# A change to a kernel

A Trainium2 kernel in raw Bass. Each change is traced through the code before it is run; then its result is given, and at the end why.

## The inputs

From the reference program:

~~~python
kernel_name = 'mk_flamingo_gated_d4_seqx_r4_7b1bfe'
~~~

The reference program's inputs, by name, type and shape:

~~~text
x: float32 [4, 512, 256]
ctx_1024: float32 [4, 512, 256]
mask_BxS2_if1: int32 [4, 512]
mask_BxS2_bk0: bool [4, 512]
g_xattn: float32 [4]
g_ffn: float32 [4]
L0_xattn_Wq: float32 [256, 256]
L0_xattn_bq: float32 [256]
L0_xattn_Wk: float32 [256, 256]
L0_xattn_bk: float32 [256]
L0_xattn_Wv: float32 [256, 256]
L0_xattn_bv: float32 [256]
L0_xattn_Wo: float32 [256, 256]
L0_xattn_bo: float32 [256]
L0_ffn_gate_w: float32 [64, 256]
L0_ffn_w_gate: float32 [64, 192, 256]
L0_ffn_w_up: float32 [64, 192, 256]
L0_ffn_w_down: float32 [64, 256, 192]
L1_xattn_igate_w: float32 [4, 768]
L1_xattn_igate_b: float32 [4]
L1_xattn_fgate_w: float32 [4, 768]
L1_xattn_fgate_b: float32 [4]
L1_xattn_out_w: float32 [256]
L1_ffn_w_router: float32 [256]
L1_ffn_W1: float32 [256, 1024]
L1_ffn_b1: float32 [1024]
L1_ffn_W2: float32 [1024, 256]
L1_ffn_b2: float32 [256]
L2_xattn_ln_g: float32 [256]
L2_xattn_ln_b: float32 [256]
L2_xattn_cln_g: float32 [256]
L2_xattn_cln_b: float32 [256]
L2_xattn_Wq: float32 [256, 1024]
L2_xattn_Wkv: float32 [256, 128]
L2_xattn_Wo: float32 [1024, 256]
L2_xattn_Wff1: float32 [256, 2048]
L2_xattn_Wff2: float32 [1024, 256]
L2_ffn_Wp1: float32 [256, 128]
L2_ffn_bp1: float32 [128]
L2_ffn_Wp2: float32 [128, 8]
L2_ffn_bp2: float32 [8]
L2_ffn_W1: float32 [8, 256, 512]
L2_ffn_b1: float32 [8, 512]
L2_ffn_W2: float32 [8, 512, 256]
L2_ffn_b2: float32 [8, 256]
L2_ffn_Wo: float32 [256, 256]
L2_ffn_bo: float32 [256]
L3_xattn_g1: float32 [256]
L3_xattn_b1: float32 [256]
L3_xattn_g2: float32 [256]
L3_xattn_b2: float32 [256]
L3_xattn_Wq: float32 [256, 1024]
L3_xattn_Wkv: float32 [256, 2048]
L3_xattn_Wout: float32 [1024, 256]
L3_ffn_weight: float32 [256, 256]
L3_ffn_bias: float32 [256]
~~~

## The kernel

This version passes the check below. Parts that the changes do not touch are left out, as marked.

~~~python
from contextlib import ExitStack, contextmanager
import concourse.bass as bass
import numpy as np
from concourse import mybir
F32 = mybir.dt.float32
BF16 = mybir.dt.bfloat16
I32 = mybir.dt.int32
U32 = mybir.dt.uint32
ALU = mybir.AluOpType
ACT = mybir.ActivationFunctionType
AX = mybir.AxisListType
P = 128
B, S, D = 4, 512, 256
NT = S // P
DC = D // P
TOK = B * S
BANK = 512
LN_EPS = 1e-5
H0, DK0 = 16, 16
HPAD = 32
QUADS = H0 * HPAD // P
E, TOPK, CAP, INTER = 64, 8, 64, 192
PAIRS = E // 2
IH = INTER // 2
SLOTS = E * CAP
# ... lines 26 to 44 left out
mult, add, subtract = ALU.mult, ALU.add, ALU.subtract
class Chain:
    def __init__(self, eng, sem):
        self.eng, self.sem, self.n = eng, sem, 0
# ... lines 49 to 52 left out
def layernorm_steps(nc, link, src, dst, stats, tiles=NT, twice=False):
    s6, mv, rstd, var, half = (x[:, 0:tiles] for x in stats)
    for t in range(tiles):
        last = nc.vector.bn_stats(s6[:, t, :], src[:, t, :])
# ... lines 57 to 61 left out
        last = nc.vector.bn_aggr(mv[:, t, :], s6[:, t, :])
# ... lines 63 to 65 left out
        for _ in range(RSQRT_STEPS):
# ... lines 67 to 86 left out
        last = nc.vector.tensor_scalar(dst[:, t, :], src[:, t, :], mv[:, t, 0:1], rstd[:, t:t + 1],
                                       subtract, mult)
# ... lines 89 to 92 left out
    for last in layernorm_steps(*args, **kwargs):
# ... lines 94 to 96 left out
    link(nc.vector.tensor_reduce(amax, src, AX.X, ALU.max, apply_absolute_value=True))
# ... lines 98 to 102 left out
        last = nc.vector.tensor_scalar(src[:, t, :], src[:, t, :], amax[:, t:t + 1], ROUND, mult, add)
# ... lines 104 to 110 left out
def attention(nc, sem, name, ps, ident, heads, groups, nk, q_of, k_of, v_of, rows, mask, bufs, out,
# ... lines 112 to 137 left out
        before, need, count = {}, [0], 0
# ... lines 139 to 146 left out
    def tensor(pe, background={}):
        before, need, _ = plan(background)
# ... lines 149 to 156 left out
        def score(n):
            g, qt, s = where(n)
# ... lines 159 to 166 left out
        def turn(n):
            pe.wait_ge(probs_ready, n + 1)
            for kb in range(banks):
# ... lines 170 to 172 left out
                for c in range(4):
                    kc = kb * 4 + c
# ... lines 175 to 198 left out
        before, _, _ = plan(background)
# ... lines 200 to 239 left out
        for job in before[steps - 1]:
            keep_job(job)
        keep_values(groups - 1)
    def scalar(act, background={}):
# ... lines 244 to 249 left out
        def keep_turned(n):
            g, qt, s = where(n)
# ... lines 252 to 267 left out
def attention_pairs(nc, sem, name, ps, ident, groups, banks, q_of, k_of, v_of, mask, bufs, out, jobs, slots,
# ... lines 269 to 299 left out
    def turned_to(p, half, j):
        n, kb = turned_at(p, half, j)
        g, qt, s = where(n)
# ... lines 303 to 306 left out
        before, need, need_values, count = {}, [0], [0], 0
# ... lines 308 to 321 left out
    def tensor(pe, background={}):
        before, need, need_values, _ = plan(background)
# ... lines 324 to 331 left out
        def score(p):
# ... lines 333 to 337 left out
            for kb in range(banks):
                for n in range(p * U, (p + 1) * U):
                    g, qt, s = where(n)
# ... lines 341 to 344 left out
        def turn(p, half):
            for j in range(2):
# ... lines 347 to 353 left out
                for c in range(4):
                    kc = kb * 4 + c
# ... lines 356 to 383 left out
    def vector(v, background={}):
        before = plan(background)[0]
# ... lines 386 to 394 left out
        def find(n):
            v.wait_ge(scores_ready, n + 1)
            x = scores(n)
            if mask is None:
                nc.vector.tensor_reduce(least[:, n % 8:n % 8 + 1], x, AX.X, ALU.min).then_inc(least_ready, 1)
# ... lines 400 to 490 left out
        for last in gen:
# ... lines 492 to 496 left out
        for n, job in enumerate(j for j in jobs if j[0] is not None):
# ... lines 498 to 513 left out
    for n, job in zip(steps, jobs):
        at.setdefault(n, []).append(job)
    return at
def program(nc, a, out):
    ctx = ExitStack()
    with ctx:
        every = []
        def sem(name, scope=ctx):
            s = scope.enter_context(nc.semaphore(name))
            every.append(s)
            return s
        def keep(name, shape, dt=F32):
            return ctx.enter_context(nc.sbuf_tensor(name, shape, dt))
# ... lines 527 to 535 left out
        x_d = nc.dram_tensor("x_scratch", [B, P, NT, D], F32, kind="Internal").ap()
        rows_d = nc.dram_tensor("normed_rows", [TOK + P, D], F32, kind="Internal").ap()
        taken_d = nc.dram_tensor("slot_token", [SLOTS, 3], U32, kind="Internal").ap()
        y_d = nc.dram_tensor("expert_rows", [TOK * TOPK, D], F32, kind="Internal").ap()
        ps = ctx.enter_context(nc.psum_tensor("ps", [P, 8, BANK], F32))
        consts = keep("consts", [P, 4, P])
        gates = keep("gates", [P, 8])
        vec = keep("vec", [P, 5, D])
# ... lines 544 to 546 left out
        place8 = keep("place8", [P, NT, TOPK], U32)
        info8 = keep("info8", [P, NT, TOPK, 3], U32)
        zero_rows = keep("zero_rows", [P, D])
        ident, upper, ones = consts[:, 0, :], consts[:, 1, :], consts[:, 2, :]
        keyrow = consts[:, 3, 0:E]
        bo0, outw1, b21, bo2, bias3 = (vec[:, i, :] for i in range(5))
# ... lines 553 to 555 left out
        ctxT = keep("ctxT", [P, DC, S])
        s6 = keep("s6", [P, 16, 6])
        mv = keep("mv", [P, 16, 2])
        stats = (s6, mv, keep("rstd", [P, 16]), keep("var", [P, 16]), keep("half", [P, 16]))
        least = keep("least", [P, 8])
# ... lines 561 to 586 stand in the diff
                    nc.gpsimd.indirect_dma_start(
                        taken_d[:, :], bass.IndirectOffsetOnAxis(place8[:, t, k:k + 1], 0), info8[:, t, k, :], None,
                        bounds_check=SLOTS - 1, oob_is_err=False).then_inc(scattered, 16)
        with nc.sbuf_tensor("early", [P, EARLY * PAIR_WORDS], F32) as early:
# ... lines 591 to 595 left out
def pair_weights(store, i):
    at = i * PAIR_WORDS
    up = store[:, at:at + UP_WORDS].rearrange("p (c e f) -> p c e f", c=DC, e=2)
    down = store[0:IH, at + UP_WORDS:at + PAIR_WORDS].rearrange("p (j e d) -> p j e d", j=2, e=2)
    return up, down
def load_pair(sp, a, place, pair, came):
    up, down = place
    sp.dma_start(up, a["L0_wgu"][pair]).then_inc(came, 16)
    sp.dma_start(down, a["L0_wd"][pair]).then_inc(came, 16)
def layer0(nc, a, allocate, every, zeroed, G):
# ... lines 606 to 619 stand in the diff
        def sem(name):
            return allocate(name, ctx)
        raw = keep("raw0", [P, NT * TOPK * E])
        junk = raw[:, :].rearrange("p (t k e) -> p t k e", t=NT, k=TOPK)
        wv_raw = raw[:, 0:DC * H0 * HPAD].rearrange("p (c h d) -> p c h d", c=DC, h=H0)
        wq, wk = keep("wq0", [P, DC, D]), keep("wk0", [P, DC, D])
        wv = keep("wv0", [P, DC, H0, DK0])
        wo = keep("wo0", [P, DC, D])
# ... lines 628 to 634 stand in the diff
        xbs = [xr[b % XS] for b in range(B)]
        maskr = [keep(f"mask0_{i}", [P, S], I32) for i in range(2)]
        masks = [maskr[b % 2] for b in range(B)]
        mask_f = keep("mask0_f", [P, S])
        mask_add = keep("mask0_add", [P, S])
# ... lines 640 to 644 left out
        qs = [shared(QUADS * S).rearrange("p (g s) -> p g s", g=QUADS) for _ in range(2)]
        kp = [shared(QUADS * S).rearrange("p (g s) -> p g s", g=QUADS) for _ in range(2)]
        vh = [shared(NT * H0 * HPAD).rearrange("p (t h d) -> p t h d", t=NT, h=H0) for _ in range(2)]
        pt = shared(RING * S).rearrange("p (n s) -> p n s", n=RING)
        ctxr = [shared(DC * S).rearrange("p (c s) -> p c s", c=DC) for _ in range(2)]
        ctxTs = [ctxr[b % 2] for b in range(B)]
# ... lines 651 to 654 left out
        on = keep("on0", [P, NT, QUADS, 4 * DK0])
# ... lines 656 to 663 left out
        before = keep("before", [P, NT + 1, E])
# ... lines 665 to 675 left out
        x_in, ctx_in, mask_in = ([sem(f"{n}0_in_{b}") for b in range(B)] for n in ("x", "ctxT", "mask"))
        wk_in, wv_in, wq_in, w_in = (sem(n + "0_in") for n in ("wk", "wv", "wq", "w"))
        strips_zero, ones_in, wv_ready = sem("strips0_zero"), sem("ones0_in"), sem("wv0_ready")
        k_in, q_in = [sem(f"k0_in_{i}") for i in range(2)], [sem(f"q0_in_{i}") for i in range(2)]
# ... lines 680 to 684 left out
        job_ready, job_kept = sem("job0_ready"), sem("job0_kept")
# ... lines 686 to 695 left out
        link = Chain(nc.vector, order)
# ... lines 697 to 716 left out
        for n, k in enumerate(at):
            at[k] += n / 10000
        job_at = sorted(at, key=lambda k: at[k])
        nth = {k: n for n, k in enumerate(job_at)}
        own = [("keys", 0, 0), ("keys", 0, 1), ("values", 0, 0), ("values", 0, 1), ("normed", 0, 0), ("normed", 0, 1), ("queries", 0, 0)]
        own_end = [(n, B - 1, i) for n in ("back", "project", "rows") for i in range(2)]
        def job(k):
            if k in own:
                return ps[:, own.index(k), :]
            return ps[:, own_end.index(k) if k in own_end else 7, :]
# ... lines 727 to 729 left out
            return base[b - 1] + 0.05 if b else -20
        def blocks(n):
# ... lines 732 to 793 stand in the diff
                def load(b):
                    sp.wait_ge(job_ready, nth["values", b - 2, 1] + 1)
                    sp.dma_start(ctxTs[b][:, :, :], a["ctxT"][b]).then_inc(ctx_in[b], 16)
                    sp.wait_ge(mask_ready, b - 1)
                    sp.dma_start(masks[b][:, :], a["mask0"][b].partition_broadcast(P)).then_inc(mask_in[b], 16)
# ... lines 799 to 805 left out
                sp.dma_start(xbs[XS][:, :, :], a["x"][XS]).then_inc(x_in[XS], 16)
                for b in range(B):
# ... lines 808 to 815 left out
                    sp.dma_start(x_d[b], x1[:, :, :]).then_inc(rows_out, 16)
# ... lines 817 to 819 left out
                sp.wait_ge(zeroed_out, 16 * (TOK // P))
            @block.gpsimd
            def _(pool):
                def clear():
                    yield -40
                    for store in kp + qs:
                        nc.gpsimd.memset(store, 0.0).then_inc(strips_zero, 1)
                def move(b):
                    yield norm_time(b) + 4.5
                    pool.wait_ge(xn_ready, b + 1)
                    if b == 0:
                        pool.wait_ge(gbo_ready, 1)
                    for t in range(NT):
                        last = nc.gpsimd.tensor_tensor(xbs[b][:, t, :], xbs[b][:, t, :], gbo[:, :], add)
                    last.then_inc(x_moved, 1)
# ... lines 835 to 841 stand in the diff
                side_by_side(clear(), *[move(b) for b in range(B)], *[hand_out(b) for b in range(B - 1)])
            @block.tensor
            def _(pe):
                def begin(k):
                    if nth[k] and k not in own and k not in own_end:
                        pe.wait_ge(job_kept, nth[k])
                def scores():
                    for n in range(NSTEP + LAG):
                        yield n
                        if n == 0:
                            pe.wait_ge(job_kept, nth["queries", 0, 1] + 1)
                            pe.wait_ge(ones_in, 16 * 4 * QUADS)
                        if n < NSTEP:
                            if n:
                                pe.wait_ge(scores_kept, n)
# ... lines 857 to 865 stand in the diff
                        if m >= 0:
                            if m:
                                pe.wait_ge(exp_ready, m)
                            for i in blocks(m):
                                b, g, kc, s = split(i)
                                if i % 16 == 0:
                                    pe.wait_ge(job_kept, nth["most", b, g] + 1)
                                last = nc.tensor.matmul(ps[:, 3 + i % WIDE, :], kp[b % 2][rows(s), g, tok(kc)], qs[b % 2][rows(s), g, :],
                                                        start=True, stop=True)
                            last.then_inc(keys_ready, 1)
                def value_products():
                    for n in range(BLOCKS // 4):
                        b, g, kc = n // 16, n // 4 % 4, n % 4
                        yield (4 * n + 3) // WIDE + LAG + 1.3
                        if n % 16 == 0:
                            pe.wait_ge(job_kept, nth["values", b, 1] + 1)
                        if kc == 0 and n:
# ... lines 883 to 889 stand in the diff
                    for i in range(2):
                        yield at["values", b, i]
# ... lines 892 to 894 left out
                        pe.wait_ge(ctx_in[b], 16)
                        for u in range(2):
                            for c in range(DC):
                                last = nc.tensor.matmul(job(k)[:, u * D:(u + 1) * D], ctxTs[b][:, c, tok(2 * i + u)],
                                                        wv[:, c, :, :].rearrange("p h d -> p (h d)"), start=c == 0, stop=c == DC - 1)
                        last.then_inc(job_ready, 1)
                def key_projections(b):
                    for i in range(2):
# ... lines 903 to 905 left out
                        pe.wait_ge(wk_in, 32)
                        pe.wait_ge(ctx_in[b], 16)
                        for c in range(DC):
                            last = nc.tensor.matmul(job(k), wk[:, c, tok(i)], ctxTs[b][:, c, :], start=c == 0, stop=c == DC - 1)
                        last.then_inc(job_ready, 1)
                def query_projections(b):
                    for c in range(DC):
                        k = ("normed", b, c)
                        yield at[k]
# ... lines 915 to 921 stand in the diff
                    for i in range(2):
                        k = ("queries", b, i)
# ... lines 924 to 926 left out
                        if i == 0:
                            pe.wait_ge(job_kept, nth["normed", b, 1] + 1)
                        for c in range(DC):
                            last = nc.tensor.matmul(job(k), wq[:, c, tok(i)], xnT[:, c, :], start=c == 0, stop=c == DC - 1)
                        last.then_inc(job_ready, 1)
                def maxima(b):
                    for g in range(QUADS):
# ... lines 934 to 936 left out
                        pe.wait_ge(most_ready, b * QUADS + g + 1)
# ... lines 938 to 952 left out
                def result(b):
                    for c in range(DC):
# ... lines 955 to 957 left out
                        pe.wait_ge(normed, b * QUADS + QUADS)
# ... lines 959 to 961 left out
                    for i in range(2):
# ... lines 963 to 965 left out
                        if i == 0:
                            pe.wait_ge(job_kept, nth["back", b, 1] + 1)
                        pe.wait_ge(w_in, 16 * 18)
# ... lines 969 to 972 left out
                def route(b):
# ... lines 974 to 984 left out
                    for t in range(NT):
                        for c in range(DC):
                            last = nc.tensor.matmul(by_tile(k)[:, t, :], x1nT[:, c, tok(t)], wgate[:, c, :],
# ... lines 988 to 999 left out
                                                                      maxima, sums, result, route)])
            @block.scalar
# ... lines 1002 to 1009 stand in the diff
                        act.wait_ge(keys_ready, n + 1)
                        free = blocks(n)[-1] - RING
# ... lines 1012 to 1014 left out
                        at_ = blocks(n)[0] % RING
                        nc.scalar.activation(pt[:, at_:at_ + many, :], ps[:, 3:3 + many, :], ACT.Exp).then_inc(exp_ready, 1)
                def keep_values():
                    for n in range(B * QUADS):
                        yield last_step(n) + LAG + 1.35
                        act.wait_ge(av_done, 4 * n + 4)
                        if n >= 2:
                            act.wait_ge(job_ready, nth["turned", (n - 2) // QUADS, (n - 2) % QUADS] + 1)
                        nc.scalar.activation(oT[n % 2][:, :], ps[:, 6, :], ACT.Copy).then_inc(av_kept, 1)
                def keep_job(k, out, **how):
                    act.wait_ge(job_ready, nth[k] + 1)
                    nc.scalar.activation(out, job(k), **how).then_inc(job_kept, 1)
                def keep_jobs(b):
                    for c in range(DC):
                        yield at["normed", b, c] + 0.35
                        if b == 0 and c == 0:
                            act.wait_ge(job_kept, 2)
                        keep_job(("normed", b, c), xnT[:, c, :], func=ACT.Copy)
                    for i in range(2):
                        yield at["queries", b, i] + 0.35
# ... lines 1035 to 1041 stand in the diff
                        keep_job(("back", b, c), onT[:, c, :], func=ACT.Copy)
                def routed(b):
                    yield base[b] + 41.6
# ... lines 1045 to 1051 left out
            @block.vector
            def _(v):
# ... lines 1054 to 1060 stand in the diff
                    v.wait_ge(wk_in, 32)
                    nc.vector.tensor_scalar(bqk[:, 0, :], bqk[:, 0, :], DK0 ** -0.5, None, mult).then_inc(bias_ready, 1)
                    for i in range(2):
                        nc.vector.memset(vh[i][:, :, :, :], 0.0)
                    v.wait_ge(wv_in, 32)
                    nc.vector.tensor_copy(wv[:, :, :, :], wv_raw[:, :, :, 0:DK0]).then_inc(wv_ready, 1)
                    v.wait_ge(wv_ready, 1)
# ... lines 1068 to 1074 stand in the diff
                        yield n + 0.1
                        v.wait_ge(scores_ready, n + 1)
                        first, many = blocks(n)[0] % 48, len(blocks(n))
                        nc.vector.tensor_reduce(mh[:, first:first + many], ps[:, 0:many, :], AX.X, ALU.max).then_inc(scores_kept, 1)
                        for i in blocks(n):
                            if i % 16 == 15:
                                v.wait_ge(scores_kept, n + 1)
                                g = i // 16
                                if g:
                                    v.wait_ge(job_ready, nth["most", (g - 1) // QUADS, (g - 1) % QUADS] + 1)
                                o = g % 3 * 16
                                nc.vector.tensor_copy(m4[:, :, :, ROW_MAX], mh[:, o:o + 16].rearrange("p (t s) -> p t s", t=NT))\
                                    .then_inc(most_ready, 1)
                def keep_maxima(b):
                    for g in range(QUADS):
                        k = ("most", b, g)
# ... lines 1091 to 1097 stand in the diff
                        yield at[k] + 0.3
                        v.wait_ge(job_ready, nth[k] + 1)
                        o = job(k).rearrange("p (t s r) -> p t s r", t=NT, s=4)
                        link(nc.vector.reciprocal(r16[:, :, :], o[:, :, :, DK0]))
                        if g == 0 and b:
                            v.wait_ge(job_ready, nth["back", b - 1, 1] + 1)
                        last = nc.vector.tensor_tensor(on[:, :, g, :].rearrange("p t (s d) -> p t s d", s=4), o[:, :, :, 0:DK0],
                                                       r16[:, :, :].unsqueeze(3).broadcast_to([P, NT, 4, DK0]), mult)
                        last.then_inc(job_kept, 1)
                        v.wait_ge(job_kept, nth[k] + 1)
                        nc.vector.memset(r16[:, 0, 0:1], 0.0).then_inc(normed, 1)
                def mask(b):
                    yield mask_time(b)
# ... lines 1111 to 1117 stand in the diff
                    for i in range(2):
                        k = ("keys", b, i)
                        yield at[k] + 0.3
                        v.wait_ge(job_ready, nth[k] + 1)
                        nc.vector.scalar_tensor_tensor(out=k_raw[:, i, :], in0=job(k), scalar=bqk[:, 1, i:i + 1], in1=mask_f[:, :],
                                                       op0=add, op1=mult).then_inc(job_kept, 1)
                def keep_values(b):
                    for i in range(2):
# ... lines 1126 to 1133 left out
                        last.then_inc(job_kept, 1)
                def norm(b):
                    yield norm_time(b)
                    v.wait_ge(x_in[b], 16)
# ... lines 1138 to 1142 left out
                def route(b):
                    t0 = base[b]
                    for i in range(2):
# ... lines 1146 to 1153 left out
                        last.then_inc(job_kept, 1)
                    v.wait_ge(job_kept, nth["project", b, 1] + 1)
# ... lines 1156 to 1159 left out
                    for c in range(DC):
# ... lines 1161 to 1163 left out
                        nc.vector.tensor_copy(x1nT[:, c, :], job(k)).then_inc(job_kept, 1)
# ... lines 1165 to 1170 left out
                    nc.vector.tensor_copy(lg[:, :, :], by_tile(k)).then_inc(job_kept, 1)
                    v.wait_ge(job_kept, nth[k] + 1)
# ... lines 1173 to 1194 left out
                    last.then_inc(job_kept, 1)
# ... lines 1196 to 1199 left out
                    v.wait_ge(job_kept, nth[k] + 1)
# ... lines 1201 to 1211 left out
                    if b:
                        v.wait_ge(scattered, b * NT * TOPK * 16)
# ... lines 1214 to 1225 left out
                    if b == 0:
                        v.wait_ge(w_in, 16 * 18)
# ... lines 1228 to 1240 left out
def experts(nc, a, sem, G):
    ps, ident, taken, rows_d, taken_d, y_d = (G[k] for k in ("ps", "ident", "taken", "rows_d", "taken_d", "y_d"))
    ones, wq3, scale3, early, early_in = (G[k] for k in ("ones", "wq3", "scale3", "early", "early_in"))
    scattered, scatter = G["scattered"], G["scatter"]
    RING = 4
    MORE = 4
    WEIGHTS = EARLY + MORE
    with ExitStack() as ctx:
        def keep(name, shape, dt=F32, count=RING):
            return [ctx.enter_context(nc.sbuf_tensor(f"{name}_{i}", shape, dt)) for i in range(count)]
        more, = keep("more", [P, MORE * PAIR_WORDS], count=1)
        places = [pair_weights(early, i) for i in range(EARLY)] + [pair_weights(more, i) for i in range(MORE)]
        came = early_in + [sem(f"more_in_{i}") for i in range(MORE)]
# ... lines 1254 to 1265 left out
        rows_in = [sem(f"xg_in_{i}") for i in range(RING)]
        y_out = [sem(f"ye_out_{i}") for i in range(RING)]
# ... lines 1268 to 1272 left out
        with nc.Block() as block:
            @block.sync
            def _(sp):
                sp.dma_start(w3[:, :, :], a["L3_w"]).then_inc(w3_in, 16)
                for n in range(EARLY, WEIGHTS):
                    load_pair(sp, a, places[n], n, came[n])
                sp.wait_ge(scattered, B * NT * TOPK * 16)
                sp.dma_start(taken[:, :, :].rearrange("p n o -> p (n o)"), taken_d.rearrange("(p n) o -> p (n o)", p=P)).then_inc(taken_in, 16)
                for n in range(WEIGHTS, PAIRS):
                    sp.wait_ge(y_ready, n - WEIGHTS + 1)
                    load_pair(sp, a, places[n % WEIGHTS], n, came[n % WEIGHTS])
                for i in range(RING):
                    sp.wait_ge(y_out[i], 16 * (PAIRS // RING))
            @block.gpsimd
            def _(pool):
                def gather(n):
                    if n >= RING:
                        pool.wait_ge(turned, n - RING + 1)
                    nc.gpsimd.indirect_dma_start(xg[n % RING][:, :], None, rows_d[:, :], bass.IndirectOffsetOnAxis(taken[:, n, 2:3], 0),
                                                 bounds_check=TOK + P - 1, oob_is_err=False).then_inc(rows_in[n % RING], 16)
                def hand_out(n):
                    pool.wait_ge(y_kept, n + 1)
                    nc.gpsimd.indirect_dma_start(y_d[:, :], bass.IndirectOffsetOnAxis(taken[:, n, 0:1], 0), y[n % RING][:, :], None,
                                                 bounds_check=TOK * TOPK - 1, oob_is_err=False).then_inc(y_out[n % RING], 16)
                scatter()
                pool.wait_ge(taken_in, 16)
                for n in range(RING):
                    gather(n)
                for n in range(PAIRS):
                    if n + RING < PAIRS:
                        gather(n + RING)
                    if n:
                        hand_out(n - 1)
                hand_out(PAIRS - 1)
# ... lines 1307 to 1363 left out
            def _(act):
                def keep_turned(n):
                    act.wait_ge(turned, n + 1)
                    if n >= RING:
                        act.wait_ge(gu_ready, n - RING + 1)
                    nc.scalar.activation(xgT[n % RING][:, :, :], ps[:, n % 2, 0:D].rearrange("p (c s) -> p c s", c=DC),
                                         ACT.Copy).then_inc(xgT_ready, 1)
                def keep_hidden(n):
                    act.wait_ge(h_turned, n + 1)
                    if n >= RING:
                        act.wait_ge(y_ready, n - RING + 1)
                    nc.scalar.activation(hT[n % RING][:, :, :], ps[0:IH, 6 + n % 2, 0:2 * P].rearrange("p (j s) -> p j s", j=2),
                                         ACT.Copy).then_inc(hT_ready, 1)
                keep_turned(0)
                for n in range(PAIRS):
                    if n + 1 < PAIRS:
                        keep_turned(n + 1)
                    act.wait_ge(gu_ready, n + 1)
                    if n >= RING:
                        act.wait_ge(h_turned, n - RING + 1)
                    nc.scalar.activation(h[n % RING][:, :], ps[:, 2 + n % 2, 0:INTER], ACT.Silu).then_inc(silu_ready, 1)
                    if n >= 1:
                        keep_hidden(n - 1)
                keep_hidden(PAIRS - 1)
            @block.vector
            def _(v):
                def hidden(n):
                    v.wait_ge(silu_ready, n + 1)
                    nc.vector.tensor_tensor(h[n % RING][:, :], h[n % RING][:, :], ps[:, 2 + n % 2, INTER:2 * INTER], mult).then_inc(h_ready, 1)
                def rows(n):
                    v.wait_ge(y_ready, n + 1)
                    if n >= RING:
                        v.wait_ge(y_out[n % RING], 16 * (n // RING))
                    nc.vector.tensor_scalar(y[n % RING][:, :], ps[:, 4 + n % 2, 0:D], weight[:, n, 1:2], None, mult).then_inc(y_kept, 1)
                link = Chain(v, w3_order)
                v.wait_ge(w3_in, 16)
                for last in quantise(nc, link, w3[:, :, :], 2, w3_s[:, 0:2], w3_s[:, 2:4]):
                    pass
                link(last)
                for o in range(2):
                    last = nc.vector.tensor_scalar(w3_d[:, o, :], ident, w3_s[:, 2 + o:3 + o], None, mult)
                last.then_inc(w3_ready, 1)
                v.wait_ge(w3_turned, 1)
                nc.vector.tensor_copy(wq3[:, :, :], ps[:, 6, :].rearrange("p (c o) -> p c o", c=DC)).then_inc(w3_kept, 1)
                nc.vector.tensor_copy(scale3[:, :], ps[:, 7, 0:D]).then_inc(w3_kept, 1)
                v.wait_ge(taken_in, 16)
                for n in range(PAIRS):
                    hidden(n)
                    if n >= 2:
                        rows(n - 2)
                for n in (PAIRS - 2, PAIRS - 1):
                    rows(n)
def layer1_weights(nc, scope):
    def keep(name, shape):
        return scope.enter_context(nc.sbuf_tensor(name, shape, F32))
# ... lines 1419 to 1428 left out
    while any(p is not None for p in places):
        n = min((p, n) for n, p in enumerate(places) if p is not None)[1]
        places[n] = next(parts[n], None)
def layer1(nc, a, allocate, every, zeroed, G):
    ps, ident, gates = (G[k] for k in ("ps", "ident", "gates"))
    x_d, y_d, outw1, b21 = (G[k] for k in ("x_d", "y_d", "outw1", "b21"))
# ... lines 1435 to 1439 left out
    with ExitStack() as ctx:
        def sem(name):
            return allocate(name, ctx)
        def keep(name, shape, dt=F32):
            return ctx.enter_context(nc.sbuf_tensor(name, shape, dt))
# ... lines 1445 to 1450 left out
        xbs = [G["xb"], keep("xb_1", [P, NT, D])]
        xns = [G["xn"], keep("xn_1", [P, NT, D])]
        xnTs = [G["xnT"], keep("xnT_1", [P, DC, S])]
        ctxTs = [G["ctxT"], keep("ctxT_1", [P, DC, S])]
# ... lines 1455 to 1491 left out
            def _(sp):
                for j in range(2):
                    load_rows(sp, j, 0)
                for dst, n in weights1:
                    whole = tuple(slice(None) for _ in dst.shape)
                    sp.dma_start(dst[whole], a[n]).then_inc(weights_in, 16)
                for j in range(2, TILES):
                    load_rows(sp, j, 0)
                sp.wait_ge(weights_in, 16 * len(weights1))
            @block.vector
            def _(v):
                for u in range(PAIR):
                    for h in range(H1):
                        o = 64 * (1 - h % 2)
                        nc.vector.memset(qHs[u][o:o + 64, h, :], 0.0)
                    nc.vector.memset(stacks[u][:, :], 0.0)
                    nc.vector.memset(vaugs[u][:, :, :, 64:65], 1.0)
                for j in range(TILES):
                    add_up(v, j)
                v.wait_ge(summed, TILES)
        for pair in range(B // PAIR):
            with zeroed(since), nc.Block() as block:
                @block.sync
                def _(sp):
                    for u in range(PAIR):
                        b, L = pair * PAIR + u, Ls[u]
                        sp.dma_start(xbs[u][:, :, :], x_d[b]).then_inc(L["x_in"], 16)
                        sp.dma_start(ctxbs[u][:, :, :], a["ctx"][b]).then_inc(L["ctx_in"], 16)
                        sp.dma_start(ctxTs[u][:, :, :], a["ctxT"][b]).then_inc(L["ctx_in"], 16)
                    if pair < B // PAIR - 1:
                        for j in range(TILES):
                            load_rows(sp, j, (pair + 1) * PAIR)
                    for u in range(PAIR):
                        sp.wait_ge(Ls[u]["x_ready"], 1)
                        sp.dma_start(x_d[pair * PAIR + u], xbs[u][:, :, :]).then_inc(Ls[u]["x_out"], 16)
                    for u in range(PAIR):
                        sp.wait_ge(Ls[u]["x_out"], 16)
                @block.gpsimd
                def _(pool):
                    def part(u):
                        for n in range(H1 * NT):
                            yield u * (LAG + 0.05) + MLSTM + n + 0.3
                            pool.wait_ge(Ls[u]["d_ready"], n + 1)
                            d = eTs[u][:, n % 4, n % NT * P:(n % NT + 1) * P]
                            nc.gpsimd.affine_select(out=d, in_=d, pattern=[[1, P]], compare_op=ALU.is_ge, fill=0.0, base=0,
                                                    channel_multiplier=-1).then_inc(Ls[u]["dmask_ready"], 1)
                    side_by_side(part(0), part(1))
                @block.tensor
                def _(pe):
                    def part(u):
                        late, after = u * LAG, u * LAG_MIX
                        L, xn, xnT, ctxT, qH, vaug = Ls[u], xns[u], xnTs[u], ctxTs[u], qHs[u], vaugs[u]
# ... lines 1544 to 1685 left out
                def _(v):
                    def part(u):
# ... lines 1688 to 1692 left out
                        rows, stack = rowss[u], stacks[u]
# ... lines 1694 to 1805 left out
def layers2to3(nc, a, sem, every, zeroed, G, out):
    ps, ident, gates = (G[k] for k in ("ps", "ident", "gates"))
    xb, xn, xnT, ctxT, stats, tmp = (G[k] for k in ("xb", "xn", "xnT", "ctxT", "stats", "tmp"))
    least, sums, recip, x_d = (G[k] for k in ("least", "sums", "recip", "x_d"))
    bo2, bias3, wq3, scale3 = (G[k] for k in ("bo2", "bias3", "wq3", "scale3"))
    with ExitStack() as ctx:
        def keep(name, shape, dt=F32):
            return ctx.enter_context(nc.sbuf_tensor(name, shape, dt))
# ... lines 1814 to 1830 left out
        vh = [keep(f"vh_{i}", [P, KEYS3 // P, P]) for i in range(2)]
# ... lines 1832 to 1859 left out
        x_in, ctx_in, mask_in, arena_in, arena3_in, out_done = (
            sem(n + "_C") for n in ("x_in", "ctx_in", "mask_in", "arena_in", "arena3_in", "out_done"))
# ... lines 1862 to 1866 left out
        link = Chain(nc.vector, order)
# ... lines 1868 to 1913 left out
        def head(s):
            return slice(64 * s, 64 * s + 64)
# ... lines 1916 to 2179 left out
        link.n = 0
# ... lines 2181 to 2187 left out
            def _(sp):
                load_next(sp, 0)
                for dst, n in loads:
                    sp.dma_start(dst, a[n]).then_inc(const_in, 16)
                load_l2(sp)
                load_l3(sp, 0)
            @block.tensor
            def _(pe):
                alone[0](pe)
                pe.wait_ge(N2["kept"], 2 * DC + 3)
                l2_tensor(pe)
                r2_tensor(pe)
            @block.scalar
            def _(act):
                l2_scalar(act)
                r2_scalar(act)
            @block.vector
            def _(v):
                alone[1](v)
                l2_vector(v)
                r2_vector(v)
            @block.gpsimd
            def _(pool):
                att2[6](pool)
        link.n = 0
# ... lines 2213 to 2218 left out
            def _(sp):
                load_next(sp, b + 1)
                sp.wait_ge(M["out_ready"], NT)
                load_l2(sp)
                store(sp, b)
                load_l3(sp, b + 1)
            @block.tensor
            def _(pe):
                l3_tensor(pe, norms)
                pe.wait_ge(att3[4], att3[5](norms)[3])
                pe.wait_ge(M["x_ready"], 1)
                l2_tensor(pe, linear)
                r2_tensor(pe)
            @block.scalar
            def _(act):
                l3_scalar(act)
                l2_scalar(act)
                r2_scalar(act)
            @block.vector
            def _(v):
                l3_vector(v, norms)
                l2_vector(v, linear)
                r2_vector(v)
            @block.gpsimd
            def _(pool):
                att2[6](pool)
        link.n = 0
# ... lines 2246 to 2248 left out
            def _(sp):
                store(sp, B - 1)
            @block.tensor
            def _(pe):
                l3_tensor(pe)
                rest[0](pe)
            @block.scalar
            def _(act):
                l3_scalar(act)
            @block.vector
            def _(v):
                l3_vector(v)
                rest[1](v)
# ... lines 2262 to 2267 left out
    def rows(w):
        return w.reshape(-1, P, w.shape[1]).transpose(1, 0, 2)
# ... lines 2270 to 2277 left out
    consts = _np.zeros((P, 4, P), _np.float32)
# ... lines 2279 to 2355 left out
~~~

## The check

Each version is built for the chip and then run in the instruction-level simulator with its race detector on. The run must end, and the outputs must be finite and agree with the reference within bounds. A version can fail by a data race, a semaphore race, a deadlock, NaN or inf, wrong values, a read of memory that it has not written, or a refusal by the build. The simulator fills memory that was never written with NaN and refuses most reads of bytes that still belong to an earlier tile.

## Change 1, to the kernel above

~~~diff
--- before.py
+++ after.py
@@ -561,26 +561,12 @@
         sums = keep("sums", [P, 8])
         recip = keep("recip", [P, 8])
         tmp = keep("tmp", [P, 2, D])
-        consts_in = sem("consts_in")
+        consts_in, gates_in, vec_in = sem("consts_in"), sem("gates_in"), sem("vec_in")
         scattered = sem("scattered")
         gates_ready = sem("gates_ready")
         fill_ready = sem("fill_ready")
         fill_out = sem("fill_out")
         no_token = keep("no_token", [P, PAIRS, 3], U32)
-        with nc.Block() as block:
-            @block.sync
-            def _(sp):
-                sp.dma_start(consts[:, :, :], a["consts"]).then_inc(consts_in, 16)
-                sp.dma_start(gates[:, :], a["gates"].partition_broadcast(P)).then_inc(consts_in, 16)
-                sp.dma_start(vec[:, :, :], a["vec"].partition_broadcast(P)).then_inc(consts_in, 16)
-                sp.wait_ge(fill_ready, 4)
-                sp.dma_start(rows_d[TOK:TOK + P, :], zero_rows[:, :]).then_inc(fill_out, 16)
-                sp.dma_start(taken_d.rearrange("(p n) o -> p (n o)", p=P), no_token[:, :, :].rearrange("p n o -> p (n o)")).then_inc(fill_out, 16)
-            @block.vector
-            def _(v):
-                nc.vector.memset(zero_rows[:, :], 0.0).then_inc(fill_ready, 1)
-                for i, value in enumerate((TOK * TOPK, 0, TOK)):
-                    nc.vector.memset(no_token[:, :, i:i + 1], value).then_inc(fill_ready, 1)
         def scatter(tiles=range(NT)):
             for t in tiles:
                 for k in range(TOPK):
@@ -606,14 +592,18 @@
     ps, ident, upper, ones, keyrow = G["ps"], G["ident"], G["upper"], G["ones"], G["keyrow"]
     gates, bo0, stats, early, early_in, zero_rows = (G[k] for k in ("gates", "bo0", "stats", "early", "early_in", "zero_rows"))
     xn, xnT, x1n, x1nT = G["xn"], G["xnT"], G["xb"], G["ctxT"]
-    x_d, rows_d, y_d = G["x_d"], G["rows_d"], G["y_d"]
+    x_d, rows_d, y_d, taken_d = (G[k] for k in ("x_d", "rows_d", "y_d", "taken_d"))
+    consts, vec, no_token = (G[k] for k in ("consts", "vec", "no_token"))
+    consts_in, gates_in, vec_in, gates_ready, fill_ready, fill_out = (
+        G[k] for k in ("consts_in", "gates_in", "vec_in", "gates_ready", "fill_ready", "fill_out"))
     place8, info8, scattered, scatter = G["place8"], G["info8"], G["scattered"], G["scatter"]
     LAG = 7
     WIDE, RING = 3, 12
     XS = 3
     BLOCKS = B * H0 * NT
     NSTEP = -(-BLOCKS // WIDE)
-    ROW_MAX, ROW_MASK = DK0, DK0 + 1
+    ROW_MASK, ROW_MAX = DK0, DK0 + 1
+    STRIP_MOVES = 8
     with ExitStack() as ctx:
         def keep(name, shape, dt=F32):
             return ctx.enter_context(nc.sbuf_tensor(name, shape, dt))
@@ -628,7 +618,8 @@
         wgate = keep("wgate0", [P, DC, E])
         bqk = keep("bqk0", [P, 2, DC])
         k_raw, q_raw = keep("k0_raw", [P, DC, S]), keep("q0_raw", [P, DC, S])
-        ones_row, zero_row = keep("ones0_row", [1, S]), keep("zero0_row", [1, S])
+        ones_row = keep("ones0_row", [1, S])
+        but_max = keep("but_max0", [P, 1])
         bv = keep("bv0", [P, H0, HPAD])
         gbo = keep("gbo0", [P, D])
         xr = [keep(f"x0_{i}", [P, NT, D]) for i in range(XS)]
@@ -732,62 +723,57 @@
             return range(n * WIDE, min(n * WIDE + WIDE, BLOCKS))
         def split(n):
             return n // 64, n // 16 % 4, n // 4 % 4, n % 4
+        def head(g, s):
+            return g % 2 * 8 + g // 2 * 4 + s
+        def to_max(s):
+            return slice(HPAD * s, HPAD * s + ROW_MAX)
         def rows(s):
             return slice(HPAD * s, HPAD * (s + 1))
         def tok(t):
             return slice(t * P, (t + 1) * P)
+        def every_group(row):
+            return row.unsqueeze(1).broadcast_to([1, QUADS, S])
         def by_tile(k):
             return job(k)[:, 0:NT * E].rearrange("p (t e) -> p t e", t=NT)
         with zeroed(since), nc.Block() as block:
             @block.sync
             def _(sp):
                 def strips(raw, store, came):
-                    for h in range(H0):
-                        sp.dma_start(store[HPAD * (h % 4):HPAD * (h % 4) + DK0, h // 4, :], raw[DK0 * (h % 8):DK0 * (h % 8 + 1), h // 8, :])\
-                            .then_inc(came, 16)
-                def marked(store, s, row):
-                    return store[HPAD * s + row:HPAD * s + row + 1, :, :]
-                def every_group(row):
-                    return row.unsqueeze(1).broadcast_to([1, QUADS, S])
+                    for p in range(STRIP_MOVES):
+                        s, g = p % 4, p // 4 * 2
+                        sp.dma_start(store[HPAD * s:HPAD * s + DK0, g:g + 2, :], raw[DK0 * p:DK0 * (p + 1), :, :]).then_inc(came, 16)
                 def key_strips(b):
                     sp.wait_ge(job_kept, nth["keys", b, 1] + 1)
                     if b >= 2:
                         sp.wait_ge(keys_ready, last_step((b - 2) * QUADS + 3) + 1)
                     strips(k_raw, kp[b % 2], k_in[b % 2])
                     for s in range(4):
-                        sp.dma_start(marked(kp[b % 2], s, ROW_MASK), every_group(mask_add[0:1, :])).then_inc(k_in[b % 2], 16)
+                        sp.dma_start(kp[b % 2][HPAD * s + ROW_MASK:HPAD * s + ROW_MASK + 1, :, :], every_group(mask_add[0:1, :])).then_inc(k_in[b % 2], 16)
                 def query_strips(b):
                     sp.wait_ge(job_kept, nth["queries", b, 1] + 1)
                     if b >= 2:
                         sp.wait_ge(keys_ready, last_step((b - 2) * QUADS + 3) + 1)
                     strips(q_raw, qs[b % 2], q_in[b % 2])
-                    for s in range(4):
-                        sp.dma_start(marked(qs[b % 2], s, ROW_MAX), every_group(zero_row[0:1, :]))\
-                            .then_inc(q_in[b % 2], 16)
                 sp.dma_start(xbs[0][:, :, :], a["x"][0]).then_inc(x_in[0], 16)
                 sp.dma_start(wk[:, :, :], a["L0_wk"]).then_inc(wk_in, 16)
-                sp.dma_start(ctxTs[0][:, :, :], a["ctxT"][0]).then_inc(ctx_in[0], 16)
-                sp.dma_start(masks[0][:, :], a["mask0"][0].partition_broadcast(P)).then_inc(mask_in[0], 16)
-                sp.dma_start(bqk[:, :, :], a["L0_bqk"]).then_inc(wk_in, 16)
+                sp.dma_start(consts[:, :, :], a["consts"]).then_inc(consts_in, 16)
                 sp.dma_start(wq[:, :, :], a["L0_wq"]).then_inc(wq_in, 16)
-                sp.dma_start(wv_raw[:, :, :, :].rearrange("p c h d -> p c (h d)"), a["L0_wv"]).then_inc(wv_in, 16)
-                sp.dma_start(bv[:, :, :].rearrange("p h d -> p (h d)"), a["L0_bv"].partition_broadcast(P)).then_inc(wv_in, 16)
-                sp.wait_ge(strips_zero, 6)
-                for i in range(2):
-                    for s in range(4):
-                        sp.dma_start(marked(kp[i], s, ROW_MAX), every_group(ones_row[0:1, :])).then_inc(ones_in, 16)
-                        sp.dma_start(marked(qs[i], s, ROW_MASK), every_group(ones_row[0:1, :])).then_inc(ones_in, 16)
+                sp.dma_start(xbs[1][:, :, :], a["x"][1]).then_inc(x_in[1], 16)
+                sp.wait_ge(strips_zero, 5)
                 key_strips(0)
                 query_strips(0)
+                sp.dma_start(ctxTs[1][:, :, :], a["ctxT"][1]).then_inc(ctx_in[1], 16)
+                sp.dma_start(masks[1][:, :], a["mask0"][1].partition_broadcast(P)).then_inc(mask_in[1], 16)
+                sp.dma_start(xbs[2][:, :, :], a["x"][2]).then_inc(x_in[2], 16)
                 sp.dma_start(wgate[:, :, :], a["L0_gate"]).then_inc(w_in, 16)
                 sp.dma_start(token_f[:, :], a["token"]).then_inc(w_in, 16)
-                for h in range(H0):
-                    sp.dma_start(wo[DK0 * (h % 8):DK0 * (h % 8 + 1), h // 8, :],
-                                 a["L0_wo"][HPAD * (h % 4):HPAD * (h % 4) + DK0, h // 4, :]).then_inc(w_in, 16)
-                sp.dma_start(xbs[1][:, :, :], a["x"][1]).then_inc(x_in[1], 16)
-                sp.dma_start(xbs[2][:, :, :], a["x"][2]).then_inc(x_in[2], 16)
-                sp.dma_start(ctxTs[1][:, :, :], a["ctxT"][1]).then_inc(ctx_in[1], 16)
-                sp.dma_start(masks[1][:, :], a["mask0"][1].partition_broadcast(P)).then_inc(mask_in[1], 16)
+                for g in range(QUADS):
+                    for s in range(4):
+                        h, p = head(g, s), g % 2 * 4 * DK0 + s * DK0
+                        sp.dma_start(wo[p:p + DK0, g // 2, :], a["L0_wo"][HPAD * (h % 4):HPAD * (h % 4) + DK0, h // 4, :]).then_inc(w_in, 16)
+                sp.wait_ge(fill_ready, 4)
+                sp.dma_start(rows_d[TOK:TOK + P, :], zero_rows[:, :]).then_inc(fill_out, 16)
+                sp.dma_start(taken_d.rearrange("(p n) o -> p (n o)", p=P), no_token[:, :, :].rearrange("p n o -> p (n o)")).then_inc(fill_out, 16)
                 y_zero = y_d.rearrange("(p i n) d -> i p n d", p=P, n=TOPK)
                 for i in range(TOK // P):
                     sp.dma_start(y_zero[i], zero_rows[:, :].unsqueeze(1).broadcast_to([P, TOPK, D])).then_inc(zeroed_out, 16)
@@ -835,7 +821,7 @@
                 def hand_out(b):
                     yield base[b] + 53
                     pool.wait_ge(placed, b + 1)
-                    pool.wait_ge(G["fill_out"], 32)
+                    pool.wait_ge(fill_out, 32)
                     for t in range(NT):
                         scatter([t])
                         pool.wait_ge(scattered, (b * NT + t + 1) * TOPK * 16)
@@ -857,9 +843,9 @@
                             for i in blocks(n):
                                 b, g, qt, s = split(i)
                                 if i % 64 == 0:
-                                    pe.wait_ge(k_in[b % 2], 16 * (H0 + QUADS) * (b // 2 + 1))
-                                    pe.wait_ge(q_in[b % 2], 16 * (H0 + QUADS) * (b // 2 + 1))
-                                last = nc.tensor.matmul(ps[:, i % WIDE, :], qs[b % 2][rows(s), g, tok(qt)], kp[b % 2][rows(s), g, :],
+                                    pe.wait_ge(k_in[b % 2], 16 * (STRIP_MOVES + 4) * (b // 2 + 1))
+                                    pe.wait_ge(q_in[b % 2], 16 * STRIP_MOVES * (b // 2 + 1))
+                                last = nc.tensor.matmul(ps[:, i % WIDE, :], qs[b % 2][to_max(s), g, tok(qt)], kp[b % 2][to_max(s), g, :],
                                                         start=True, stop=True)
                             last.then_inc(scores_ready, 1)
                         m = n - LAG
@@ -883,7 +869,7 @@
                             pe.wait_ge(av_kept, n // 4)
                         pe.wait_ge(exp_ready, (4 * n + 3) // WIDE + 1)
                         for s in range(4):
-                            last = nc.tensor.matmul(ps[rows(s), 6, :], vh[b % 2][:, kc, 4 * g + s, :], pt[:, (4 * n + s) % RING, :],
+                            last = nc.tensor.matmul(ps[rows(s), 6, :], vh[b % 2][:, kc, head(g, s), :], pt[:, (4 * n + s) % RING, :],
                                                     start=kc == 0, stop=kc == 3)
                         last.then_inc(av_done, 1)
                 def projections(b):
@@ -915,7 +901,7 @@
                         begin(k)
                         pe.wait_ge(xn_ready, b + 1)
                         if b == 0:
-                            pe.wait_ge(G["consts_in"], 48)
+                            pe.wait_ge(consts_in, 16)
                         for t in range(NT):
                             last = nc.tensor.transpose(job(k)[:, tok(t)], xn[:, t, c * P:(c + 1) * P], ident)
                         last.then_inc(job_ready, 1)
@@ -1002,8 +988,21 @@
             def _(act):
                 def opening():
                     yield -30
-                    act.wait_ge(G["consts_in"], 48)
-                    nc.scalar.activation(gates[:, :], gates[:, :], ACT.Tanh).then_inc(G["gates_ready"], 1)
+                    act.dma_start(ctxTs[0][:, :, :], a["ctxT"][0]).then_inc(ctx_in[0], 16)
+                    act.dma_start(masks[0][:, :], a["mask0"][0].partition_broadcast(P)).then_inc(mask_in[0], 16)
+                    act.dma_start(bqk[:, :, :], a["L0_bqk"]).then_inc(wk_in, 16)
+                    act.dma_start(wv_raw[:, :, :, :].rearrange("p c h d -> p c (h d)"), a["L0_wv"]).then_inc(wv_in, 16)
+                    act.dma_start(bv[:, :, :].rearrange("p h d -> p (h d)"), a["L0_bv"].partition_broadcast(P)).then_inc(wv_in, 16)
+                    act.dma_start(gates[:, :], a["gates"].partition_broadcast(P)).then_inc(gates_in, 16)
+                    act.dma_start(vec[:, :, :], a["vec"].partition_broadcast(P)).then_inc(vec_in, 16)
+                    act.wait_ge(strips_zero, 5)
+                    for i in range(2):
+                        for s in range(4):
+                            act.dma_start(kp[i][HPAD * s + ROW_MAX:HPAD * s + ROW_MAX + 1, :, :], every_group(ones_row[0:1, :])).then_inc(ones_in, 16)
+                            act.dma_start(qs[i][HPAD * s + ROW_MASK:HPAD * s + ROW_MASK + 1, :, :], every_group(ones_row[0:1, :])).then_inc(ones_in, 16)
+                    yield -9.8
+                    act.wait_ge(gates_in, 16)
+                    nc.scalar.activation(gates[:, :], gates[:, :], ACT.Tanh).then_inc(gates_ready, 1)
                 def exponents():
                     for n in range(NSTEP):
                         yield n + LAG + 0.15
@@ -1035,7 +1034,7 @@
                         if b == 0 and i == 0:
                             act.wait_ge(bias_ready, 1)
                         if b and i == 0:
-                            act.wait_ge(q_in[(b - 1) % 2], 16 * (H0 + QUADS) * ((b - 1) // 2 + 1))
+                            act.wait_ge(q_in[(b - 1) % 2], 16 * STRIP_MOVES * ((b - 1) // 2 + 1))
                         keep_job(("queries", b, i), q_raw[:, i, :], func=ACT.Identity, bias=bqk[:, 0, i:i + 1], scale=DK0 ** -0.5)
                     for c in range(DC):
                         yield at["back", b, c] + 0.35
@@ -1054,7 +1053,6 @@
                 def opening():
                     yield -40
                     nc.vector.memset(ones_row[:, :], 1.0).then_inc(strips_zero, 1)
-                    nc.vector.memset(zero_row[:, :], 0.0).then_inc(strips_zero, 1)
                     nc.vector.memset(before[:, 0, :], 0.0)
                     nc.vector.memset(m4[:, :, :, :], 0.0)
                     yield -18
@@ -1068,7 +1066,14 @@
                     for i in range(2):
                         nc.vector.memset(vh[i][:, :, :, DK0:DK0 + 1], 1.0)
                     yield -9.5
-                    v.wait_ge(G["gates_ready"], 1)
+                    v.wait_ge(consts_in, 16)
+                    link(nc.vector.tensor_reduce(but_max[:, :], ident.rearrange("p (s r) -> p r s", s=4)[:, ROW_MAX, :], AX.X, add))
+                    link(nc.vector.tensor_scalar(but_max[:, :], but_max[:, :], -1.0, 1.0, mult, add))
+                    nc.vector.memset(zero_rows[:, :], 0.0).then_inc(fill_ready, 1)
+                    for i, value in enumerate((TOK * TOPK, 0, TOK)):
+                        nc.vector.memset(no_token[:, :, i:i + 1], value).then_inc(fill_ready, 1)
+                    v.wait_ge(gates_ready, 1)
+                    v.wait_ge(vec_in, 16)
                     nc.vector.tensor_scalar(gbo[:, :], bo0, gates[:, 0:1], None, mult).then_inc(gbo_ready, 1)
                 def searches():
                     for n in range(NSTEP):
@@ -1091,7 +1096,7 @@
                         yield at[k] + 0.05
                         v.wait_ge(job_ready, nth[k] + 1)
                         q = qs[b % 2][:, g, :]
-                        nc.vector.tensor_tensor(q, q, job(k), subtract).then_inc(job_kept, 1)
+                        nc.vector.scalar_tensor_tensor(out=q, in0=q, scalar=but_max[:, 0:1], in1=job(k), op0=mult, op1=subtract).then_inc(job_kept, 1)
                 def divide(b):
                     for g in range(QUADS):
                         k = ("turned", b, g)
@@ -1111,7 +1116,7 @@
                     v.wait_ge(mask_in[b], 16)
                     link(nc.vector.tensor_scalar(mask_f[:, :], masks[b][:, :], 0.0, None, ALU.not_equal))
                     if b:
-                        v.wait_ge(k_in[(b - 1) % 2], 16 * (H0 + QUADS) * ((b - 1) // 2 + 1))
+                        v.wait_ge(k_in[(b - 1) % 2], 16 * (STRIP_MOVES + 4) * ((b - 1) // 2 + 1))
                     nc.vector.tensor_scalar(mask_add[:, :], mask_f[:, :], NEG1E9, -NEG1E9, mult, add).then_inc(mask_ready, 1)
                     v.wait_ge(mask_ready, b + 1)
                 def keep_keys(b):
~~~

### Trace

1. Hunks in order.
- Program: adds `gates_in` and `vec_in`; drops the opening block that loaded `consts`, `gates`, `vec` and filled `rows_d`, `taken_d`.
- layer0 head: takes more names from `G`; `ROW_MASK` becomes 16, `ROW_MAX` 17; `STRIP_MOVES = 8`.
- Buffers: `zero_row` goes, `but_max` [P,1] comes.
- Helpers `head`, `to_max`, `every_group`; strips move two groups per DMA; SP load order changes; `wo` is permuted; the fills move here.
- gpsimd: `fill_out` renamed locally.
- Tensor: waits of 16*12 and 16*8, 17-row score operands, `vh` index `head(g, s)`, `consts_in` at 16.
- Scalar: issues loads and the ones DMAs; the tanh waits for `gates_in`; `q_in` threshold.
- Vector: `zero_row` memset gone, `but_max` built, fills written, `keep_maxima` uses `scalar_tensor_tensor`, `k_in` threshold.

2. Strip mapping. `raw[DK0*p:DK0*(p+1), :, :]` holds head c*8+p in chunk c. It goes to strip s=p%4, groups p//4*2 + c. p=0: heads 0 and 8 reach groups 0 and 1, strip 0. p=5: heads 5 and 13 reach groups 2 and 3, strip 1. p=7: heads 7 and 15 reach groups 2 and 3, strip 3. `head(g, s)` gives head(1,0)=8, head(2,1)=5, head(3,3)=8+4+3=15. All agree. Source and destination are both [16,2,512], and each keeps its partitions in dim 0, as the Trainium skill's SBUF page requires.

3. Do values and the output weight follow that permutation? `vh` is fed by `wv` in natural head order, and the product now reads `vh[...][:, kc, head(g, s), :]`. `on` stores by g, then s, so its transposed chunk is g//2 and its partition g%2*64+16s. `wo[p:p+DK0, g//2, :]` has p = g%2*64 + 16s and source head h. For g=3, s=3: p=112, chunk 1, h=15; for g=1, s=0: p=64, chunk 0, h=8. These match. `w_in` receives 2+16 increments of 16, meeting `16 * 18`.

4. Strip counts. Keys send 8 strips and 4 mask rows per batch, 192 on `k_in[b % 2]`; queries send 8, or 128. Tensor waits for batch 0: 192 and 128; for batch 3: 384 and 256. The vector mask for b=3 waits `k_in[0]` at 384 because (b-1)//2+1 = 2 (batches 0 and 2); for b=2 it waits `k_in[1]` at 192. The scalar wait on `q_in` follows the same form with 128. Counts close.

5. Constant rows. `strips_zero` gets one from `ones_row` and four from `kp + qs`, total 5, the value both SP and scalar await. The ones DMAs number 2*4*2=16, so `ones_in` ends at 256; `16 * 4 * QUADS` is 256. Do they overlap strip DMAs on the other queue? Strips write strip rows 0–15, the mask writes `kp` row 16, ones write `kp` row 17 and `qs` row 16. All are disjoint, and the memsets precede them through `strips_zero`.

6. Without the zero row, can an old maximum enter the scores? For batch 2, `qs[0]` row 17 still holds -max from batch 0. `to_max(s)` is 32s to 32s+16 inclusive, 17 rows, on both operands. It includes row 16, where q is one and the key row is the mask, and leaves row 17 out. For s=3 it spans partitions 96–112, starting at a legal row tile. Output banks `i % WIDE` are 0,1,2 as before, so row tiles in one step still use separate banks.

7. `but_max`. The view `ident.rearrange("p (s r) -> p r s", s=4)[:, 17, :]` is [P,4], columns 17, 49, 81, 113. The sum is 1 exactly on those partitions, else 0. Then -1*x+1 gives 0 there and 1 elsewhere. `v.wait_ge(consts_in, 16)` covers the one DMA now on that semaphore. Both producers go through `link`, the ordering chain used for dependent vector operations. The body of `Chain` is left out.

8. `keep_maxima`: q*but_max - job. `m4` is zero except column 17, so transposed partition 32s+17 holds the maximum. Row 17 becomes 0*old-max; the old value is memset zero or a finite earlier maximum, so 0*NaN does not arise. Row 16 becomes 1-0; rows 0–15 are unchanged. `in0` and the scalar are in SBUF starting at partition 0, and `in1` alone is PSUM, so the one-PSUM-input limit in the Trainium skill's PSUM page holds. The transposed products use full `rows(s)`: kp row 17 is one times -max, kp row 16 is mask times one. The numbers are right.

9. Does the full-partition write to q race with the next `query_strips`? For b=2 SP waits `keys_ready` of the final step of batch 0, which follows every `most` job of batch 0 through `job_kept`. Within a batch, `scores_ready` waits precede `most_ready`, so the score reads of that group are finished. It is ordered.

10. Moved loads. `ctxTs[0]`, `masks[0]`, `bqk`, `wv_raw` and `bv` are now issued by scalar under their old semaphores. `wk_in` collects one DMA from SP and one from scalar, and its waiters ask for the complete 32; `wv_in` likewise 32. Since the full sum is awaited, completion order across queues does not matter. Batch 0 keys therefore do not depend on an SP line after `key_strips(0)`. `ctxTs[1]` and `masks[1]` come after `query_strips(0)`, which needs only batch 0 jobs.

11. Who reads the constants without a fence now? PE waits `consts_in` before its first printed `ident` use. The vector engine waits for it at -9.5, for `vec_in` before `bo0`, and for `gates_ready` before `gates`. Scalar waits `gates_in` before the tanh. The other transposes follow on the same PE stream. The `G` construction is in omitted lines; `consts`, `vec` and `no_token` must be keys there, which the print neither shows nor contradicts.

12. Fills. `fill_ready` gets 1+3=4 from vector and SP waits 4 before reading `zero_rows` and `no_token`; the `y_zero` DMAs follow that wait. `fill_out` gets 32 and `pool.wait_ge(fill_out, 32)` precedes the first scatter into `taken_d`. Later gathers run on the same pool after it. Closed.

13. Is there a wait cycle? Scalar at -30 needs `strips_zero`, supplied by vector and pool at -40. The tanh's own wait at -9.8 is only for its DMA, issued at -30. Vector at -9.5 needs the tanh. Pool's `move(0)` at -15.5 waits `gbo_ready`, but pool's only earlier work is `clear`, and no printed vector line before -9.5 waits on pool. SP waits `fill_ready` after `query_strips(0)`, and the vector fills do not need any SP DMA after that point. The exact job times are left out, but the new waits point forward in the printed times.

14. Space falls by almost 2 KiB per partition (`zero_row`), with 4 bytes of data added in `but_max`; two semaphores are new.

15. Weighing: no fault is found. The riskiest new access is the reuse of q with its old maximum, closed by `to_max(s)` in the scores and by `scalar=but_max[:, 0:1]` with `op0=mult` in the update. The remaining doubt lies in omitted `G` and job-time lines. The forecast is a pass.

Verdict before the run: it passes the check (chance of passing: 85 in 100).

### Result

The version passed the check.

## Why change 1 passed

A near version failed with a data race:

~~~text
RaceCondition: Single-core race (core 0)
WRITE(early) without proper synchronization with prior op WRITE(early) which is Pool instruction #5, but this WRITE is only synchronized with Pool instructions through #4. The current op is SDMA packets on HWDGE queue of SP (qSPDynamicHW) engines 0,1,2,3,4,5,6,7,8,9,10,11,12,13,14,15 (#5 on engine 0).
Prior Instruction I-234 :  PL Memset out=[dt.float32@early_set+4096:[[23040, 128], [1, 2048]]] mode=Const constant=0  update:S[strips0_zero]++1
[cut]
~~~

From that version to this one:

~~~diff
--- before.py
+++ after.py
@@ -760,4 +760,5 @@
                 sp.dma_start(wq[:, :, :], a["L0_wq"]).then_inc(wq_in, 16)
                 sp.dma_start(xbs[1][:, :, :], a["x"][1]).then_inc(x_in[1], 16)
+                sp.wait_ge(strips_zero, 5)
                 key_strips(0)
                 query_strips(0)
~~~

The easiest place to break is the first write of the strips. `clear()` on gpsimd memsets each store of `kp + qs` in full, and SP's `strips` then writes rows of the same stores. `key_strips(0)` itself waits only for `job_kept`, which comes from the projection and the vector copies into `k_raw`. No printed line makes those wait for the four Pool memsets. The waits inside `key_strips` on `keys_ready` start at `b >= 2`.

The near version differs only by lacking `sp.wait_ge(strips_zero, 5)` before `key_strips(0)`. Its message names a Pool `Memset` of [128, 2048] fp32 inside `early_set`, carrying `S[strips0_zero]++1`, against an SP DMA synchronised only through Pool #4. The size is one store, `QUADS * S` = 2048. That the pair is `kp[0]` and its first strip DMA is likely: the message names only `early`, and the body of `shared` is left out.

With the line, SP waits for 5: one from `ones_row` plus four memsets. Five is the total, so the wait cannot pass before every memset. Scalar's own `act.wait_ge(strips_zero, 5)` orders its ones rows and scalar's later work, but nothing printed makes SP wait for it before `key_strips(0)`. The rule comes from the message: a DMA over bytes another engine wrote needs synchronisation with that write. On a chip, a late memset could erase strip data; not run.

The trace in hindsight. The forecast was right. Step 5 decided it: it counted `strips_zero` to 5, noted that SP and scalar both await it, and put the memsets before the row writes. The last step ranked the reuse of `q` with `but_max` as riskiest, while the near run points to the memset order of step 5. Step 13 rested on a guess that `return base[b - 1] + 0.05 if b else -20` belongs to `norm_time`, whose header is left out; step 11 rested on the unseen construction of `G`, and step 7 on the unseen body of `Chain`. The pass settles these doubts for the simulator: the names exist, no wait cycle forms, and the linked operations are ordered.

To carry over. When DMAs that overwrite parts of a cleared buffer are reordered or split over two issuing engines, check that each issuing engine is ordered behind the clears it overwrites before its own first write, as here by a wait for their full count or by a signal sent behind such a wait; a wait on the other engine, or on the data's source, whose signal is not itself behind the clears does not order it.
